# A change to a kernel

A Trainium2 kernel in raw Bass. Each change is traced through the code before it is run; then its result is given, and at the end why.

## The inputs

From the reference program:

~~~python
kernel_name = 'mk_adj_resnorm_d1_adj_r2_b98219'
_drawn_inputs = setup_inputs
def setup_inputs(seed: int=0):
    np.random.seed(seed)
    _w = jnp.asarray
    def _rec_inputs():
        import jax
        import jax.numpy as jnp
        _gk = jax.random.key(seed)
        x = -8.776e-05 + 1 * jax.random.normal(jax.random.fold_in(_gk, 1), (10000, 128), jnp.float32)
        _a = jax.random.bernoulli(jax.random.fold_in(_gk, 2), 0.0016, (10000, 10000))
        _a = jnp.logical_or(_a, jnp.eye(10000, dtype=bool))
        _af = _a.astype(jnp.float32)
        _af = _af * jax.random.uniform(jax.random.fold_in(_gk, 3), (10000, 10000), jnp.float32, 0.05, 1)
        adj = _af
        return (x, adj)
    x, adj = _rec_inputs()
    def _L0_gnn_setup():
        import jax, jax.numpy as jnp
        import numpy as np
        N_USER = 10000
        N_ITEM = 10000
        HID = 128
        key = jax.random.key(seed)
        k1, k2, k3, k4, k5, k6, k7 = jax.random.split(key, 7)
        scale = 1.0 / np.sqrt(HID)
        return {'user_feat': jax.random.normal(k1, (N_USER, HID), dtype=jnp.float32), 'item_feat': jax.random.normal(k2, (N_ITEM, HID), dtype=jnp.float32), 'adj': jax.random.uniform(k3, (N_USER, N_ITEM), dtype=jnp.float32), 'W_item': jax.random.uniform(k4, (HID, HID), dtype=jnp.float32, minval=-scale, maxval=scale), 'b_item': jax.random.uniform(k5, (HID,), dtype=jnp.float32, minval=-scale, maxval=scale), 'W_user': jax.random.uniform(k6, (HID, HID), dtype=jnp.float32, minval=-scale, maxval=scale), 'b_user': jax.random.uniform(k7, (HID,), dtype=jnp.float32, minval=-scale, maxval=scale)}
    _L0_gnn_all = _L0_gnn_setup()
    _L0_gnn_in = {k: v for k, v in _L0_gnn_all.items() if k in ('item_feat', 'W_item', 'b_item', 'W_user', 'b_user')}
    del _L0_gnn_all
    return {'x': x, 'adj': adj, 'L0_gnn_item_feat': _L0_gnn_in['item_feat'], 'L0_gnn_W_item': _L0_gnn_in['W_item'], 'L0_gnn_b_item': _L0_gnn_in['b_item'], 'L0_gnn_W_user': _L0_gnn_in['W_user'], 'L0_gnn_b_user': _L0_gnn_in['b_user']}
def setup_inputs(seed=0):
    import zlib
    import numpy as np
    out = dict(_drawn_inputs(seed))
    spreads = {}
    factors = {}
    for name, (base, spread) in spreads.items():
        noise = np.random.default_rng([zlib.crc32(name.encode()), seed]).standard_normal(out[name].shape)
        drawn = base * np.exp(spread * noise) if base else spread * noise
        out[name] = jnp.asarray(drawn.astype(out[name].dtype))
    for name, factor in factors.items():
        out[name] = (out[name] * factor).astype(out[name].dtype)
    return out
~~~

## The kernel

This version passes the check below. Parts that the changes do not touch are left out, as marked.

~~~python
from contextlib import ExitStack
from dataclasses import dataclass
import concourse.bass as bass
from concourse import mybir
F32 = mybir.dt.float32
F32R = mybir.dt.float32r
ALU = mybir.AluOpType
ACT = mybir.ActivationFunctionType
P = 128
SQ = 32
QUADS = P // SQ
BANDS = 512 // SQ
N_USER = 10000
N_ITEM = 10000
HID = 128
EPS = 1e-5
WIDE = 512
NARROW = N_USER % WIDE
GROUPS = N_USER // WIDE + 1
LOOP_PAIRS = (GROUPS - 4) // 2
BLOCKS = WIDE // P
FULL = N_ITEM // P
TAIL = N_ITEM - FULL * P
USER = FULL
PER_TILE = 4
TILES = (FULL + 2) // PER_TILE
LAST = TILES - 1
LAST_FULL = FULL - LAST * PER_TILE
NARROW_PER_TILE = PER_TILE * WIDE // NARROW
NARROW_TILES = (FULL + 2) // NARROW_PER_TILE + 1
AT_USER, AT_FULL = 1, 2
PACK_HI, PACK_LO, PACK_HI_AGAIN = 0, 32, 64
PACKS = (PACK_HI, PACK_LO, PACK_HI_AGAIN)
HALVES = ((0, 2), (2, PER_TILE))
STEPS = TILES + 1
ADJ_RING = 5
PART_RING = 4
H_PS_RING = 4
WARM = 5
OWN_SLOTS = 6
GUEST_FROM = 3
GUESTS = (ADJ_RING - GUEST_FROM) * PER_TILE
ITEM_SLOTS = OWN_SLOTS + GUESTS
ITEM_LOADS = ((0, 1), (1, 2), (2, 3), (3, 4), (4, 6), (6, 8), (8, 10), (10, 14), (14, 18), (18, 20))
FIRST_ITEMS = (0, P)
ITEM_RANGES = [(max(a * PER_TILE * P, P), min(b * PER_TILE * P, N_ITEM)) for a, b in ITEM_LOADS]
HALVES_BEFORE = 9
HIGH_HALF_AFTER = (11, 13)
LOW_HALF_AFTER = (13, 15)
EARLY_BLOCKS = 16
LATE_BLOCK_AFTER = {3: 16, 5: 17, 7: 18, 9: 19}
TAIL_AFTER_ADD = 16
POOL_LOWS = 9
LOW_BLOCKS_FROM = 4
@dataclass(frozen=True)
class EpilogueAt:
    relu: int
    add_x: int
    turn: int
    sums: int
    gather_sums: int
    total: int
    spread_mean: int
    square: int
    sum_squares: int
    gather_squares: int
    total_squares: int
    std: int
    rstd: int
    spread_rstd: int
BESIDE_WIDE = EpilogueAt(relu=4, add_x=5, turn=6, sums=7, gather_sums=8, total=9, spread_mean=10, square=12,
                         sum_squares=13, gather_squares=14, total_squares=15, std=15, rstd=16, spread_rstd=17)
BESIDE_NARROW = EpilogueAt(relu=4, add_x=5, turn=5, sums=5, gather_sums=6, total=6, spread_mean=7, square=9,
                           sum_squares=9, gather_squares=10, total_squares=10, std=11, rstd=11, spread_rstd=11)
LOAD_X_AT = 10
STORE_AT = 2
def later(g, n):
    return not isinstance(g, int) or g >= n
def narrow(g):
    return isinstance(g, int) and g == GROUPS - 1
def width(g):
    return NARROW if narrow(g) else WIDE
def tiles(g):
    return NARROW_TILES if narrow(g) else TILES
def last(g):
    return tiles(g) - 1
def tile_places(g, t):
    n = NARROW_PER_TILE if narrow(g) else PER_TILE
    return range(n) if t < last(g) else range(AT_FULL, AT_FULL + FULL - last(g) * n)
def epilogue_at(g):
    return BESIDE_NARROW if narrow(g) else BESIDE_WIDE
def tile_of(ring, slot, g):
    u = width(g)
    if u == WIDE:
        return ring[:, slot]
    flat = ring[:, slot].rearrange("p c u -> p (c u)")
    return flat[:, 0:NARROW_PER_TILE * u].rearrange("p (c u) -> p c u", u=u)
def blocks(g):
    return -(-width(g) // P)
def adj_count(g, t):
    return g * 16 * (TILES // ADJ_RING) + 16 * (t // ADJ_RING + 1)
def steps_to(g, t):
    if t < 0:
        return steps_to(g - 1, TILES + t)
    return g * STEPS + t + 2 + (1 if t == last(g) else 0)
def full_chunks(t):
    return PER_TILE if t < LAST else LAST_FULL
def chunk(g, t, c):
    n = NARROW_PER_TILE if narrow(g) else PER_TILE
    if t < last(g):
        return t * n + c
    return USER if c == AT_USER else t * n + c - AT_FULL
def parts(g, t):
    steps = steps_to(g, t)
    if t == last(g):
        return [(range(AT_USER, AT_FULL), steps - 1), (tile_places(g, t), steps)]
    if t == 0 and not later(g, 1):
        return [(range(*HALVES[0]), steps - 1), (range(*HALVES[1]), steps)]
    return [(tile_places(g, t), steps)]
def gnn_kernel(nc, adj_t, adj_tail, x_t, adj_narrow, tail_narrow, x_narrow, item_t, w_item_t, bias_w_user, out, out_last):
    with ExitStack() as ctx:
        def sb(name, shape, dt=F32):
            return ctx.enter_context(nc.sbuf_tensor(name, shape, dt))
        def psum(name, shape):
            return ctx.enter_context(nc.psum_tensor(name, shape, F32))
        def sem(name):
            return ctx.enter_context(nc.semaphore(name))
# ... lines 128 to 130 left out
        tail_in = sb("tail_in", [P, WIDE])
        tail_pack = sb("tail_pack", [P, WIDE], F32R)
        xg = sb("xg", [P, WIDE])
        h_hi = sb("h_hi", [P, USER + 1, HID], F32R)
        with nc.sbuf_tensor("h_full", [P, USER + 1, HID], F32) as h_full:
            pass
        h_lo = sb("h_lo", [P, USER + 1, HID], F32R)
        h_pack = sb("h_pack", [P, HID], F32R)
        h_tail = sb("h_tail", [P, HID])
        items = sb("items", [P, OWN_SLOTS, PER_TILE * P])
        w_item = sb("w_item", [P, HID])
        w_all = sb("w_all", [P, 2 * HID + 1])
        eps = sb("eps", [P, 1])
        ident = sb("ident", [P, P])
        part = sb("part", [P, BANDS])
        gathered = sb("gathered", [SQ, QUADS, BANDS])
        total = sb("total", [SQ, BANDS])
        std_32 = sb("std_32", [SQ, BANDS])
# ... lines 149 to 151 left out
        stats = sb("stats", [P, blocks(GROUPS - 1), 6])
        moments = sb("moments", [P, blocks(GROUPS - 1), 2])
        std = sb("std", [P, blocks(GROUPS - 1)])
        rstd = sb("rstd", [P, blocks(GROUPS - 1)])
        shift = sb("shift", [P, blocks(GROUPS - 1)])
        items_tail = sb("items_tail", [P, P])
        z_t = items[:, 0, :]
        z_b = items[:, 1, :].rearrange("p (n j) -> p n j", j=SQ)
        normed_last = items[:, 1, :].rearrange("p (b n) -> p b n", b=BLOCKS)
        centred = items[:, 2, :].rearrange("p (n j) -> p n j", j=SQ)
        squares = items[:, 3, :].rearrange("p (n j) -> p n j", j=SQ)
        bias_item = w_all[:, 0:HID]
        w_user = w_all[:, HID:2 * HID]
        bias_user = w_all[:, 2 * HID:2 * HID + 1]
        acc = [psum(f"acc{i}", [P, 512]) for i in range(2)]
        z_ps = psum("z_ps", [P, BLOCKS, HID])
        h_ps = [psum(f"h_ps{i}", [P, PER_TILE, HID]) for i in range(H_PS_RING)]
        adj_landed = [sem(f"adj_landed{i}") for i in range(ADJ_RING)]
        half_landed = sem("half_landed")
        item_landed = [sem(f"item_landed{i}") for i in range(len(ITEM_LOADS))]
        items_tail_made = sem("items_tail_made")
        tail_landed = sem("tail_landed")
        x_landed = sem("x_landed")
        w_item_landed = sem("w_item_landed")
        first_items_landed = sem("first_items_landed")
        weights_landed = sem("weights_landed")
        out_stored = sem("out_stored")
# ... lines 179 to 181 left out
        tail_in_zeroed = sem("tail_in_zeroed")
        pads_ready = sem("pads_ready")
        h_product = sem("h_product")
        h_full_made = sem("h_full_made")
# ... lines 186 to 188 left out
        h_lo_made = sem("h_lo_made")
        h_lo_made_dve = sem("h_lo_made_dve")
        h_pack_made = sem("h_pack_made")
        hi_made = sem("hi_made")
        lo_made = sem("lo_made")
        tile_done = sem("tile_done")
        relu_done = sem("relu_done")
        z_added = sem("z_added")
        z_turned = sem("z_turned")
        summed = sem("summed")
        gathered_in = sem("gathered_in")
        totalled = sem("totalled")
        mean_spread = sem("mean_spread")
# ... lines 202 to 210 left out
        shift_done = sem("shift_done")
        out_ready = sem("out_ready")
        def item_tiles(t, cols):
            at = t % ITEM_SLOTS
            if at < OWN_SLOTS:
                return items[:, :, :].rearrange("p s n -> p (s n)")[:, at * PER_TILE * P:at * PER_TILE * P + cols]
            slot, at = divmod(at - OWN_SLOTS, PER_TILE)
            return adj[:, GUEST_FROM + slot].rearrange("p c u -> p (c u)")[:, at * WIDE:at * WIDE + cols]
        def item_load(t):
            return [a <= t < b for a, b in ITEM_LOADS].index(True)
        def item_rows(first, end):
            return item_t[P * first:P * end].rearrange("(p n) -> p n", p=P)
        block = ctx.enter_context(nc.Block())
        @block.sync
        def _(sp):
            def load_items(n):
                a, b = ITEM_LOADS[n]
                if b > ITEM_SLOTS:
                    sp.wait_ge(h_product, b - ITEM_SLOTS)
                first, end = ITEM_RANGES[n]
                skip = first - a * PER_TILE * P
                slots = item_tiles(a, skip + end - first)
                sp.dma_start(slots[:, skip:], item_rows(first, end)).then_inc(item_landed[n], 16)
            def load_adj(g, t):
                if later(g, 1) or t >= ADJ_RING:
                    sp.wait_ge(lo_made, steps_to(g, t - ADJ_RING))
                elif t >= GUEST_FROM:
                    sp.wait_ge(h_product, OWN_SLOTS + (t - GUEST_FROM + 1) * PER_TILE)
                places = tile_places(g, t)
                k = chunk(g, t, places[0])
                u = width(g)
                tail_rows = adj_tail[g] if u == WIDE else tail_narrow
                first, n = P * k * u, len(places)
                rows = (adj_t[g] if u == WIDE else adj_narrow)[first:first + P * n * u]
                if t == last(g):
                    if not later(g, 1):
                        sp.wait_ge(tail_in_zeroed, 1)
                    for at in PACKS:
                        sp.dma_start(tail_in[at:at + TAIL, 0:u], tail_rows).then_inc(tail_landed, 16)
                sp.dma_start(tile_of(adj, t % ADJ_RING, g)[:, places[0]:places[-1] + 1, :],
                             rows.rearrange("(p c u) -> p c u", p=P, u=u)).then_inc(adj_landed[t % ADJ_RING], 16)
            def load_first_half(half):
                a, b = HALVES[half]
                rows = adj_t[0, 0:P * PER_TILE * WIDE].rearrange("(p c u) -> p c u", p=P, u=WIDE)
                sp.dma_start(adj[:, 0, a:b, :], rows[:, a:b, :]).then_inc(adj_landed[0] if half else half_landed, 16)
            def load_x(g):
                if later(g, 1):
                    sp.wait_ge(z_added, g)
                u = width(g)
                sp.dma_start(xg[:, 0:u], x_t[g] if u == WIDE else x_narrow).then_inc(x_landed, 16)
            def store(g):
                sp.wait_ge(out_ready, g + 1)
                if isinstance(g, int) and g == GROUPS - 1:
                    n = blocks(g)
                    sp.dma_start(out_last, normed_last[:, 0:n, :]).then_inc(out_stored, 16)
                else:
                    sp.dma_start(out[g], items[:, 1, :]).then_inc(out_stored, 16)
            def load_group(g):
                for t in range(tiles(g)):
                    if t == STORE_AT and later(g, 2):
                        store(g - 2)
                    if t == LOAD_X_AT:
                        load_x(g)
                    load_adj(g, t)
            sp.dma_start(w_item[:, :], w_item_t).then_inc(w_item_landed, 16)
            for n in range(len(ITEM_LOADS)):
                if n == HALVES_BEFORE:
                    load_first_half(0)
                    load_first_half(1)
                load_items(n)
            for t in range(1, TILES):
                if t == LOAD_X_AT:
                    load_x(0)
                load_adj(0, t)
            load_group(1)
            with sp.Fori(1, LOOP_PAIRS + 1) as i:
                load_group(2 * i)
                load_group(2 * i + 1)
# ... lines 289 to 291 left out
            store(GROUPS - 1)
            sp.wait_ge(out_stored, 16 * GROUPS)
        @block.tensor
        def _(pe):
            def warm_up():
                ones = nc.const_aps.tensor(1.0, [P, P], F32)
                for b in range(WARM):
                    nc.tensor.matmul(z_ps[:, b % BLOCKS, :], ones, ones, start=True, stop=True)
# ... lines 300 to 314 left out
            def tile_product(g, t, parity):
                s = t % PART_RING
                u = width(g)
                into = acc[parity][:, 0:u]
                high, low = tile_of(adj_hi, s, g), tile_of(adj_lo, s, g)
                for places, steps in parts(g, t):
                    pe.wait_ge(hi_made, steps)
                    for c in places:
                        k = chunk(g, t, c)
                        nc.tensor.matmul(into, h_hi[:, k, :], high[:, c, :], start=(k == 0), stop=False)
                        nc.tensor.matmul(into, h_lo[:, k, :], high[:, c, :], start=False, stop=False)
                    pe.wait_ge(lo_made, steps)
                    if t == last(g) and AT_USER in places:
                        nc.tensor.matmul(into, h_pack[:, :], tail_pack[:, 0:u], start=False, stop=False)
                    for c in places:
                        k = chunk(g, t, c)
                        mm = nc.tensor.matmul(into, h_hi[:, k, :], low[:, c, :], start=False, stop=(k == FULL - 1))
                mm.then_inc(tile_done, 1)
            def turn_back(g):
                pe.wait_ge(z_added, g + 1)
                for b in range(blocks(g)):
                    mm = nc.tensor.transpose(z_ps[:, b, :], z_t[:, b * P:b * P + P], ident[:, :])
                mm.then_inc(z_turned, 1)
            def group(g, parity):
                if later(g, 2):
                    pe.wait_ge(relu_done, g - 1)
                for t in range(tiles(g)):
                    tile_product(g, t, parity)
            warm_up()
            pe.wait_ge(w_item_landed, 16)
            for t in range(TILES):
                project_items(t)
            for t in range(TILES):
                if t == LAST:
                    pe.wait_ge(w_lo_made, 1)
                    pe.wait_ge(h_pack_made, 1)
                if t < POOL_LOWS:
                    pe.wait_ge(h_lo_made, t + 1)
                else:
                    pe.wait_ge(h_lo_made_dve, t + 1 - POOL_LOWS)
                tile_product(0, t, 0)
            pe.wait_ge(pads_ready, 1)
            group(1, 1)
            with pe.Fori(1, LOOP_PAIRS + 1) as i:
                group(2 * i, 0)
                group(2 * i + 1, 1)
            group(GROUPS - 2, 0)
            group(GROUPS - 1, 1)
            turn_back(GROUPS - 1)
        @block.scalar
        def _(act):
            def split_hi(g, t):
                a, s = t % ADJ_RING, t % PART_RING
                u = width(g)
                places = tile_places(g, t)
                into, source = tile_of(adj_hi, s, g), tile_of(adj, a, g)
                if later(g, 1) or t >= PART_RING:
                    act.wait_ge(tile_done, g * TILES + t - PART_RING + 1)
                if t == last(g):
                    act.wait_ge(tail_landed, 16 * len(PACKS) * (g + 1))
                    nc.scalar.copy(tail_pack[:, 0:u], tail_in[:, 0:u])
                    act.wait_ge(x_landed, 16 * (g + 1))
                    nc.scalar.copy(into[:, AT_USER, :], xg[:, 0:u]).then_inc(hi_made, 1)
                act.wait_ge(adj_landed[a], adj_count(g, t))
                nc.scalar.copy(into[:, places[0]:places[-1] + 1, :],
                               source[:, places[0]:places[-1] + 1, :]).then_inc(hi_made, 1)
            def split_hi_half(half):
                a, b = HALVES[half]
                act.wait_ge(adj_landed[0] if half else half_landed, 16)
                nc.scalar.copy(adj_hi[:, 0, a:b, :], adj[:, 0, a:b, :]).then_inc(hi_made, 1)
            def split_h(t):
                n = full_chunks(t)
                act.wait_ge(h_full_made, t + 1)
                if t == LAST:
                    nc.scalar.copy(h_pack[:, :], h_tail[:, :])
                k = t * PER_TILE
                nc.scalar.copy(h_hi[:, k:k + n, :], h_full[:, k:k + n, :]).then_inc(h_hi_made, 1)
            def relu(g, parity):
                act.wait_ge(tile_done, g * TILES + tiles(g))
                if later(g, 1):
                    act.wait_ge(z_turned, g)
                u = width(g)
                nc.scalar.activation(z_t[:, 0:u], acc[parity][:, 0:u], ACT.Relu,
                                     bias=bias_user).then_inc(relu_done, 1)
            def gather(n):
                act.wait_ge(summed, n)
                if later(n, 2):
                    act.wait_ge(totalled, n - 1)
                for q in range(QUADS):
                    ins = nc.scalar.copy(gathered[:, q, :], part[q * SQ:q * SQ + SQ, :])
                ins.then_inc(gathered_in, 1)
            def spread_mean(g):
                act.wait_ge(totalled, 2 * g + 1)
                if later(g, 1):
                    act.wait_ge(centred_made, g)
                for q in range(QUADS):
                    ins = nc.scalar.mul(minus_mean[q * SQ:q * SQ + SQ, :], total[:, :], -1.0 / HID)
                ins.then_inc(mean_spread, 1)
            def square(g):
                act.wait_ge(centred_made, g + 1)
                if later(g, 1):
                    act.wait_ge(summed, 2 * g)
                nc.scalar.activation(squares, centred, ACT.Square).then_inc(squared, 1)
            def deviation_32(g):
                act.wait_ge(totalled, 2 * g + 2)
                if later(g, 1):
                    act.wait_ge(rstd_32_done, g)
                nc.scalar.activation(std_32[:, :], total[:, :], ACT.Sqrt, bias=eps[0:SQ, 0:1],
                                     scale=1.0 / HID).then_inc(std_32_done, 1)
            def spread_rstd(g):
                act.wait_ge(rstd_32_done, g + 1)
                if later(g, 1):
                    act.wait_ge(out_ready, g)
                for q in range(QUADS):
                    ins = nc.scalar.copy(rstd_all[q * SQ:q * SQ + SQ, :], rstd_32[:, :])
                ins.then_inc(rstd_spread, 1)
            def deviation_last():
                act.wait_ge(moments_done, 1)
                nc.scalar.activation(std[:, :], moments[:, :, 1], ACT.Sqrt, bias=eps[:, 0:1]).then_inc(std_done, 1)
            def normalise_last(g):
                act.wait_ge(shift_done, 1)
                act.wait_ge(out_stored, 16 * g)
                for b in range(blocks(g)):
                    ins = nc.scalar.activation(normed_last[:, b, :], z_ps[:, b, :], ACT.Identity,
                                               bias=shift[:, b:b + 1], scale=rstd[:, b:b + 1])
                ins.then_inc(out_ready, 1)
            def group(g, parity):
                at = epilogue_at(g)
                for t in range(tiles(g)):
                    split_hi(g, t)
                    if t == at.relu:
                        relu(g - 1, 1 - parity)
                    if t == at.gather_sums:
                        gather(2 * (g - 1) + 1)
                    if t == at.spread_mean:
                        spread_mean(g - 1)
                    if t == at.square:
                        square(g - 1)
                    if t == at.gather_squares:
                        gather(2 * (g - 1) + 2)
                    if t == at.std:
                        deviation_32(g - 1)
                    if t == at.spread_rstd:
                        spread_rstd(g - 1)
            act.dma_start(item_tiles(0, P), item_rows(*FIRST_ITEMS)).then_inc(first_items_landed, 16)
            act.dma_start(w_all[:, :], bias_w_user).then_inc(weights_landed, 16)
            for t in range(EARLY_BLOCKS):
                split_h(t)
                if t in HIGH_HALF_AFTER:
                    split_hi_half(HIGH_HALF_AFTER.index(t))
            for t in range(1, TILES):
                if t == LAST:
                    act.wait_ge(weights_landed, 16)
                    nc.scalar.copy(h_hi[:, USER, :], w_user).then_inc(w_hi_made, 1)
                split_hi(0, t)
                if t in LATE_BLOCK_AFTER:
                    split_h(LATE_BLOCK_AFTER[t])
            act.wait_ge(pads_ready, 1)
            group(1, 1)
            with act.Fori(1, LOOP_PAIRS + 1) as i:
                group(2 * i, 0)
                group(2 * i + 1, 1)
            group(GROUPS - 2, 0)
            group(GROUPS - 1, 1)
            relu(GROUPS - 1, 1)
            deviation_last()
            normalise_last(GROUPS - 1)
        @block.gpsimd
        def _(pool):
            nc.gpsimd.memset(ident[:, :], 0.0).then_inc(ident_zeroed, 1)
            pool.wait_ge(ident_zeroed, 1)
            nc.gpsimd.affine_select(out=ident[:, :], in_=ident[:, :], compare_op=ALU.not_equal, fill=1.0,
                                    base=0, pattern=[[-1, P]], channel_multiplier=1).then_inc(ident_ready, 1)
            nc.gpsimd.memset(items_tail[:, :], 0.0).then_inc(items_tail_zeroed, 1)
            for t in range(POOL_LOWS):
                n = full_chunks(t)
                k = t * PER_TILE
                pool.wait_ge(h_hi_made, t + 1)
                nc.gpsimd.tensor_tensor(h_lo[:, k:k + n, :], h_full[:, k:k + n, :],
                                        h_hi[:, k:k + n, :].bitcast(F32), ALU.subtract).then_inc(h_lo_made, 1)
            again = slice(PACK_HI_AGAIN, PACK_HI_AGAIN + TAIL)
            pool.wait_ge(h_lo_made, POOL_LOWS)
            pool.wait_ge(h_hi_made, TILES)
            nc.gpsimd.tensor_tensor(h_pack[again, :], h_tail[again, :],
                                    h_pack[again, :].bitcast(F32), ALU.subtract).then_inc(h_pack_made, 1)
            pool.wait_ge(h_pack_made, 1)
            pool.wait_ge(w_hi_made, 1)
            nc.gpsimd.tensor_tensor(h_lo[:, USER, :], w_user, h_hi[:, USER, :].bitcast(F32),
                                    ALU.subtract).then_inc(w_lo_made, 1)
            def centre_and_scale(g):
                pool.wait_ge(z_turned, g + 1)
                pool.wait_ge(mean_spread, g + 1)
                if later(g, 1):
                    pool.wait_ge(out_ready, g)
                nc.gpsimd.tensor_tensor(centred, z_b, minus_mean[:, :, None].to_broadcast([P, BANDS, SQ]),
                                        ALU.add).then_inc(centred_made, 1)
                pool.wait_ge(centred_made, g + 1)
                pool.wait_ge(rstd_spread, g + 1)
                nc.gpsimd.tensor_tensor(z_b, centred, rstd_all[:, :, None].to_broadcast([P, BANDS, SQ]),
                                        ALU.mult).then_inc(out_ready, 1)
            centre_and_scale(0)
            with pool.Fori(1, LOOP_PAIRS + 1) as i:
                centre_and_scale(2 * i - 1)
                centre_and_scale(2 * i)
            centre_and_scale(GROUPS - 3)
            centre_and_scale(GROUPS - 2)
        @block.vector
        def _(dve):
            def add_item_bias(t):
                n = full_chunks(t)
                k = t * PER_TILE
                dve.wait_ge(h_product, t + 1)
                if t == LAST:
                    nc.vector.tensor_tensor(h_tail[:, :], h_ps[t % H_PS_RING][:, n, :], bias_item, ALU.add)
                nc.vector.tensor_tensor(h_full[:, k:k + n, :], h_ps[t % H_PS_RING][:, 0:n, :],
                                        bias_item[:, None, :].to_broadcast([P, n, HID]),
                                        ALU.add).then_inc(h_full_made, 1)
            def copy_items_tail():
                dve.wait_ge(items_tail_zeroed, 1)
                dve.wait_ge(item_landed[item_load(LAST)], 16)
                cols = (FULL - LAST * PER_TILE) * P
                landed = item_tiles(LAST, cols + TAIL)[:, cols:cols + TAIL]
                packs = items_tail[:, 0:len(PACKS) * PACK_LO].rearrange("p (n c) -> p n c", c=PACK_LO)[:, :, 0:TAIL]
                nc.vector.tensor_copy(packs, landed[:, None, :].to_broadcast([P, len(PACKS), TAIL])).then_inc(
                    items_tail_made, 1)
            def split_h_lo(t):
                n = full_chunks(t)
                k = t * PER_TILE
                dve.wait_ge(h_hi_made, t + 1)
                nc.vector.tensor_tensor(h_lo[:, k:k + n, :], h_full[:, k:k + n, :],
                                        h_hi[:, k:k + n, :].bitcast(F32), ALU.subtract).then_inc(h_lo_made_dve, 1)
            def split_lo(g, t):
                a, s = t % ADJ_RING, t % PART_RING
                u = width(g)
                places = tile_places(g, t)
                into, high, source = tile_of(adj_lo, s, g), tile_of(adj_hi, s, g), tile_of(adj, a, g)
                if t == last(g):
                    low = slice(PACK_LO, PACK_LO + TAIL)
                    dve.wait_ge(hi_made, steps_to(g, t) - 1)
                    nc.vector.tensor_tensor(tail_pack[low, 0:u], tail_in[low, 0:u],
                                            tail_pack[low, 0:u].bitcast(F32), ALU.subtract)
                    nc.vector.tensor_tensor(into[:, AT_USER, :], xg[:, 0:u], high[:, AT_USER, :].bitcast(F32),
                                            ALU.subtract).then_inc(lo_made, 1)
                dve.wait_ge(hi_made, steps_to(g, t))
                nc.vector.tensor_tensor(into[:, places[0]:places[-1] + 1, :], source[:, places[0]:places[-1] + 1, :],
                                        high[:, places[0]:places[-1] + 1, :].bitcast(F32),
                                        ALU.subtract).then_inc(lo_made, 1)
            def split_lo_half(half):
                a, b = HALVES[half]
                dve.wait_ge(hi_made, half + 1)
                nc.vector.tensor_tensor(adj_lo[:, 0, a:b, :], adj[:, 0, a:b, :],
                                        adj_hi[:, 0, a:b, :].bitcast(F32), ALU.subtract).then_inc(lo_made, 1)
            def add_x(g):
                dve.wait_ge(relu_done, g + 1)
                u = width(g)
                nc.vector.tensor_tensor(z_t[:, 0:u], z_t[:, 0:u], xg[:, 0:u], ALU.add).then_inc(z_added, 1)
            def turn(g):
                dve.wait_ge(z_added, g + 1)
                if later(g, 1):
                    dve.wait_ge(out_stored, 16 * g)
                nc.vector.transpose(items[:, 1, :], z_t).then_inc(z_turned, 1)
            def sum_bands(g):
                dve.wait_ge(z_turned, g + 1)
                if later(g, 1):
                    dve.wait_ge(gathered_in, 2 * g)
                nc.vector.tensor_reduce(part[:, :], z_b, mybir.AxisListType.X, ALU.add).then_inc(summed, 1)
            def sum_square_bands(g):
                dve.wait_ge(squared, g + 1)
                dve.wait_ge(gathered_in, 2 * g + 1)
                nc.vector.tensor_reduce(part[:, :], squares, mybir.AxisListType.X, ALU.add).then_inc(summed, 1)
            def total_sums(g):
                dve.wait_ge(gathered_in, 2 * g + 1)
                if later(g, 1):
                    dve.wait_ge(std_32_done, g)
                nc.vector.tensor_reduce(total[:, :], gathered[:, :, :].rearrange("p q n -> p n q"),
                                        mybir.AxisListType.X, ALU.add).then_inc(totalled, 1)
            def total_squares(g):
                dve.wait_ge(gathered_in, 2 * g + 2)
                dve.wait_ge(mean_spread, g + 1)
                nc.vector.tensor_reduce(total[:, :], gathered[:, :, :].rearrange("p q n -> p n q"),
                                        mybir.AxisListType.X, ALU.add).then_inc(totalled, 1)
            def reciprocal_32(g):
                dve.wait_ge(std_32_done, g + 1)
                if later(g, 1):
                    dve.wait_ge(rstd_spread, g)
                nc.vector.reciprocal(rstd_32[:, :], std_32[:, :]).then_inc(rstd_32_done, 1)
            def statistics_last(g):
                dve.wait_ge(z_turned, g + 1)
                for b in range(blocks(g)):
                    ins = nc.vector.bn_stats(stats[:, b, :], z_ps[:, b, :])
                ins.then_inc(stats_done, 1)
            def aggregate_last(g):
                dve.wait_ge(stats_done, 1)
                dve.nop(nofuse=True)
                for b in range(blocks(g)):
                    ins = nc.vector.bn_aggr(moments[:, b, :], stats[:, b, :])
                ins.then_inc(moments_done, 1)
            def reciprocal_last():
                dve.wait_ge(std_done, 1)
                nc.vector.reciprocal(rstd[:, :], std[:, :]).then_inc(rstd_done, 1)
            def mean_shift_last():
                dve.wait_ge(rstd_done, 1)
                nc.vector.scalar_tensor_tensor(out=shift[:, :], in0=moments[:, :, 0], scalar=-1.0,
                                               in1=rstd[:, :], op0=ALU.mult, op1=ALU.mult).then_inc(shift_done, 1)
            def group(g):
                at = epilogue_at(g)
                for t in range(tiles(g)):
                    split_lo(g, t)
                    if t == at.add_x:
                        add_x(g - 1)
                    if t == at.turn:
                        turn(g - 1)
                    if t == at.sums:
                        sum_bands(g - 1)
                    if t == at.total:
                        total_sums(g - 1)
                    if t == at.sum_squares:
                        sum_square_bands(g - 1)
                    if t == at.total_squares:
                        total_squares(g - 1)
                    if t == at.rstd:
                        reciprocal_32(g - 1)
            nc.vector.memset(tail_in[:, :], 0.0).then_inc(tail_in_zeroed, 1)
            nc.vector.memset(eps[:, :], EPS).then_inc(pads_ready, 1)
            dve.wait_ge(weights_landed, 16)
            for t in range(TILES):
                add_item_bias(t)
                if t == TAIL_AFTER_ADD:
                    copy_items_tail()
                if t in LOW_HALF_AFTER:
                    split_lo_half(LOW_HALF_AFTER.index(t))
            for t in range(1, TILES):
                split_lo(0, t)
                if t >= LOW_BLOCKS_FROM and POOL_LOWS + t - LOW_BLOCKS_FROM < TILES:
                    split_h_lo(POOL_LOWS + t - LOW_BLOCKS_FROM)
            group(1)
            with dve.Fori(1, LOOP_PAIRS + 1) as i:
                group(2 * i)
                group(2 * i + 1)
            group(GROUPS - 2)
            group(GROUPS - 1)
            add_x(GROUPS - 1)
            statistics_last(GROUPS - 1)
            aggregate_last(GROUPS - 1)
            reciprocal_last()
            mean_shift_last()
def kernel(x, adj, L0_gnn_item_feat, L0_gnn_W_item, L0_gnn_b_item, L0_gnn_W_user, L0_gnn_b_user):
    import numpy as np
    import concourse.bacc as bacc
    from concourse.bass_utils import run_bass_kernel_spmd
    full = FULL * P
    wide = N_USER - NARROW
    adj, x = np.asarray(adj), np.asarray(x)
    def in_tiles(chunks, per_tile):
        return np.concatenate([chunks[:, :, c:c + per_tile].reshape(len(chunks), -1)
                               for c in range(0, FULL, per_tile)], axis=1)
    items = np.asarray(L0_gnn_item_feat).T
    groups = adj[:wide].reshape(GROUPS - 1, WIDE, N_ITEM)
    arrays = {
        "adj_t": in_tiles(groups[:, :, :full].reshape(GROUPS - 1, WIDE, FULL, P).transpose(0, 3, 2, 1), PER_TILE),
        "adj_tail": np.ascontiguousarray(groups[:, :, full:].transpose(0, 2, 1)),
        "x_t": np.ascontiguousarray(x[:wide].reshape(GROUPS - 1, WIDE, HID).transpose(0, 2, 1)),
        "adj_narrow": in_tiles(adj[wide:, :full].reshape(1, NARROW, FULL, P).transpose(0, 3, 2, 1), NARROW_PER_TILE)[0],
        "tail_narrow": np.ascontiguousarray(adj[wide:, full:].T),
        "x_narrow": np.ascontiguousarray(x[wide:].T),
        "item_t": np.concatenate([items[:, a:b].ravel() for a, b in [FIRST_ITEMS, *ITEM_RANGES]]),
        "w_item_t": np.ascontiguousarray(np.asarray(L0_gnn_W_item).T),
        "bias_w_user": np.concatenate([np.broadcast_to(np.asarray(L0_gnn_b_item), (P, HID)),
                                       np.asarray(L0_gnn_W_user).T, np.asarray(L0_gnn_b_user)[:, None]], axis=1),
    }
    nc = bacc.Bacc("TRN2", target_bir_lowering=False, num_devices=1)
    args = [nc.dram_tensor(n, v.shape, mybir.dt.from_np(v.dtype), kind="ExternalInput").ap() for n, v in arrays.items()]
    out = nc.dram_tensor("out", (GROUPS - 1, P, WIDE), F32, kind="ExternalOutput").ap()
    out_last = nc.dram_tensor("out_last", (P, blocks(GROUPS - 1), HID), F32, kind="ExternalOutput").ap()
    gnn_kernel(nc, *args, out, out_last)
    r = run_bass_kernel_spmd(nc, [arrays], core_ids=[0])
    got = r.results[0]["out"].reshape(GROUPS - 1, QUADS, SQ, BANDS, SQ).transpose(0, 3, 2, 1, 4)
    last = r.results[0]["out_last"].transpose(1, 0, 2).reshape(-1, HID)[:NARROW]
    return np.concatenate([got.reshape(wide, HID), last])
~~~

## The check

Each version is built for the chip and then run in the instruction-level simulator with its race detector on. The run must end, and the outputs must be finite and agree with the reference within bounds. A version can fail by a data race, a semaphore race, a deadlock, NaN or inf, wrong values, a read of memory that it has not written, or a refusal by the build. The simulator fills memory that was never written with NaN and refuses most reads of bytes that still belong to an earlier tile. The race detector takes semaphore waits and drains, with what follows from them, as order. Queue order serves between TensorE's matmuls and transposes, except in the row-tile case below; on another engine it does not order a compute instruction's write after an earlier compute instruction's read, whatever the distance. It also counts as data races, when nothing orders them, two engines on one PSUM bank and 32-partition quadrant, reads included; two matmuls from different row tiles of one tiling mode into one bank and quadrant; and two Pool instructions in which different Q7 cores both read or both write the same 16 partitions, the cores being counted from each operand's start partition. A wait on an engine's compute instruction covers its earlier compute instructions. Most reads of SBUF or PSUM bytes last written under another tensor's name are refused, padding included.

## Change 1, to the kernel above

~~~diff
--- before.py
+++ after.py
@@ -54,8 +54,7 @@
 LOW_BLOCKS_FROM = 4
 @dataclass(frozen=True)
 class EpilogueAt:
-    relu: int
-    add_x: int
+    finish: int
     turn: int
     sums: int
     gather_sums: int
@@ -68,12 +67,18 @@
     std: int
     rstd: int
     spread_rstd: int
-BESIDE_WIDE = EpilogueAt(relu=4, add_x=5, turn=6, sums=7, gather_sums=8, total=9, spread_mean=10, square=12,
+BESIDE_WIDE = EpilogueAt(finish=4, turn=6, sums=7, gather_sums=8, total=9, spread_mean=10, square=12,
                          sum_squares=13, gather_squares=14, total_squares=15, std=15, rstd=16, spread_rstd=17)
-BESIDE_NARROW = EpilogueAt(relu=4, add_x=5, turn=5, sums=5, gather_sums=6, total=6, spread_mean=7, square=9,
+BESIDE_NARROW = EpilogueAt(finish=4, turn=5, sums=5, gather_sums=6, total=6, spread_mean=7, square=9,
                            sum_squares=9, gather_squares=10, total_squares=10, std=11, rstd=11, spread_rstd=11)
 LOAD_X_AT = 10
 STORE_AT = 2
+PIECES = ((0, P), (P, NARROW))
+PIECE_BLOCKS = ((0,), (1, 2))
+BIAS_ROW = TAIL
+PACKED_ROWS = TAIL + 1
+BIAS_ROWS = (PACK_HI + BIAS_ROW, PACK_HI_AGAIN + BIAS_ROW)
+BIAS_BEFORE = 6
 def later(g, n):
     return not isinstance(g, int) or g >= n
 def narrow(g):
@@ -117,7 +122,7 @@
     if t == 0 and not later(g, 1):
         return [(range(*HALVES[0]), steps - 1), (range(*HALVES[1]), steps)]
     return [(tile_places(g, t), steps)]
-def gnn_kernel(nc, adj_t, adj_tail, x_t, adj_narrow, tail_narrow, x_narrow, item_t, w_item_t, bias_w_user, out, out_last):
+def gnn_kernel(nc, adj_t, adj_tail, x_t, adj_narrow, tail_narrow, x_narrow, item_t, w_item_t, bias_w_user, b_user, out, out_last):
     with ExitStack() as ctx:
         def sb(name, shape, dt=F32):
             return ctx.enter_context(nc.sbuf_tensor(name, shape, dt))
@@ -139,7 +144,7 @@
         h_tail = sb("h_tail", [P, HID])
         items = sb("items", [P, OWN_SLOTS, PER_TILE * P])
         w_item = sb("w_item", [P, HID])
-        w_all = sb("w_all", [P, 2 * HID + 1])
+        w_all = sb("w_all", [P, 2 * HID])
         eps = sb("eps", [P, 1])
         ident = sb("ident", [P, P])
         part = sb("part", [P, BANDS])
@@ -157,15 +162,15 @@
         items_tail = sb("items_tail", [P, P])
         z_t = items[:, 0, :]
         z_b = items[:, 1, :].rearrange("p (n j) -> p n j", j=SQ)
-        normed_last = items[:, 1, :].rearrange("p (b n) -> p b n", b=BLOCKS)
+        normed_last = items[:, 4, :].rearrange("p (b n) -> p b n", b=BLOCKS)
         centred = items[:, 2, :].rearrange("p (n j) -> p n j", j=SQ)
         squares = items[:, 3, :].rearrange("p (n j) -> p n j", j=SQ)
         bias_item = w_all[:, 0:HID]
         w_user = w_all[:, HID:2 * HID]
-        bias_user = w_all[:, 2 * HID:2 * HID + 1]
         acc = [psum(f"acc{i}", [P, 512]) for i in range(2)]
         z_ps = psum("z_ps", [P, BLOCKS, HID])
         h_ps = [psum(f"h_ps{i}", [P, PER_TILE, HID]) for i in range(H_PS_RING)]
+        last_ps = [z_ps[:, 0, :], h_ps[0][:, 0, :], h_ps[1][:, 0, :]]
         adj_landed = [sem(f"adj_landed{i}") for i in range(ADJ_RING)]
         half_landed = sem("half_landed")
         item_landed = [sem(f"item_landed{i}") for i in range(len(ITEM_LOADS))]
@@ -192,7 +197,13 @@
         hi_made = sem("hi_made")
         lo_made = sem("lo_made")
         tile_done = sem("tile_done")
-        relu_done = sem("relu_done")
+        ones_made = sem("ones_made")
+        ones_landed = sem("ones_landed")
+        b_user_landed = sem("b_user_landed")
+        piece_done = sem("piece_done")
+        block_turned = sem("block_turned")
+        first_ready = sem("first_ready")
+        rest_ready = sem("rest_ready")
         z_added = sem("z_added")
         z_turned = sem("z_turned")
         summed = sem("summed")
@@ -256,14 +267,27 @@
             def load_x(g):
                 if later(g, 1):
                     sp.wait_ge(z_added, g)
+                else:
+                    sp.wait_ge(ones_landed, 16 * len(BIAS_ROWS))
                 u = width(g)
                 sp.dma_start(xg[:, 0:u], x_t[g] if u == WIDE else x_narrow).then_inc(x_landed, 16)
+            def load_ones():
+                sp.wait_ge(tail_in_zeroed, 1)
+                sp.wait_ge(ones_made, 1)
+                for row in BIAS_ROWS:
+                    sp.dma_start(tail_in[row:row + 1, :], xg[0:1, :]).then_inc(ones_landed, 16)
+            def load_b_user():
+                sp.wait_ge(h_full_made, TILES)
+                for row in BIAS_ROWS:
+                    sp.dma_start(h_tail[row:row + 1, :], b_user).then_inc(b_user_landed, 16)
             def store(g):
-                sp.wait_ge(out_ready, g + 1)
-                if isinstance(g, int) and g == GROUPS - 1:
+                if narrow(g):
+                    sp.wait_ge(first_ready, 1)
+                    sp.wait_ge(rest_ready, 1)
                     n = blocks(g)
                     sp.dma_start(out_last, normed_last[:, 0:n, :]).then_inc(out_stored, 16)
                 else:
+                    sp.wait_ge(out_ready, g + 1)
                     sp.dma_start(out[g], items[:, 1, :]).then_inc(out_stored, 16)
             def load_group(g):
                 for t in range(tiles(g)):
@@ -279,6 +303,9 @@
                     load_first_half(1)
                 load_items(n)
             for t in range(1, TILES):
+                if t == BIAS_BEFORE:
+                    load_ones()
+                    load_b_user()
                 if t == LOAD_X_AT:
                     load_x(0)
                 load_adj(0, t)
@@ -330,14 +357,14 @@
                         k = chunk(g, t, c)
                         mm = nc.tensor.matmul(into, h_hi[:, k, :], low[:, c, :], start=False, stop=(k == FULL - 1))
                 mm.then_inc(tile_done, 1)
-            def turn_back(g):
-                pe.wait_ge(z_added, g + 1)
-                for b in range(blocks(g)):
-                    mm = nc.tensor.transpose(z_ps[:, b, :], z_t[:, b * P:b * P + P], ident[:, :])
-                mm.then_inc(z_turned, 1)
+            def turn_back():
+                for p, bs in enumerate(PIECE_BLOCKS):
+                    pe.wait_ge(piece_done, p + 1)
+                    for b in bs:
+                        nc.tensor.transpose(last_ps[b], z_t[:, b * P:b * P + P], ident[:, :]).then_inc(block_turned, 1)
             def group(g, parity):
                 if later(g, 2):
-                    pe.wait_ge(relu_done, g - 1)
+                    pe.wait_ge(z_added, g - 1)
                 for t in range(tiles(g)):
                     tile_product(g, t, parity)
             warm_up()
@@ -360,7 +387,7 @@
                 group(2 * i + 1, 1)
             group(GROUPS - 2, 0)
             group(GROUPS - 1, 1)
-            turn_back(GROUPS - 1)
+            turn_back()
         @block.scalar
         def _(act):
             def split_hi(g, t):
@@ -386,16 +413,10 @@
                 n = full_chunks(t)
                 act.wait_ge(h_full_made, t + 1)
                 if t == LAST:
+                    act.wait_ge(b_user_landed, 16 * len(BIAS_ROWS))
                     nc.scalar.copy(h_pack[:, :], h_tail[:, :])
                 k = t * PER_TILE
                 nc.scalar.copy(h_hi[:, k:k + n, :], h_full[:, k:k + n, :]).then_inc(h_hi_made, 1)
-            def relu(g, parity):
-                act.wait_ge(tile_done, g * TILES + tiles(g))
-                if later(g, 1):
-                    act.wait_ge(z_turned, g)
-                u = width(g)
-                nc.scalar.activation(z_t[:, 0:u], acc[parity][:, 0:u], ACT.Relu,
-                                     bias=bias_user).then_inc(relu_done, 1)
             def gather(n):
                 act.wait_ge(summed, n)
                 if later(n, 2):
@@ -431,19 +452,14 @@
             def deviation_last():
                 act.wait_ge(moments_done, 1)
                 nc.scalar.activation(std[:, :], moments[:, :, 1], ACT.Sqrt, bias=eps[:, 0:1]).then_inc(std_done, 1)
-            def normalise_last(g):
+            def normalise_last():
                 act.wait_ge(shift_done, 1)
-                act.wait_ge(out_stored, 16 * g)
-                for b in range(blocks(g)):
-                    ins = nc.scalar.activation(normed_last[:, b, :], z_ps[:, b, :], ACT.Identity,
-                                               bias=shift[:, b:b + 1], scale=rstd[:, b:b + 1])
-                ins.then_inc(out_ready, 1)
-            def group(g, parity):
+                nc.scalar.activation(normed_last[:, 0, :], last_ps[0], ACT.Identity,
+                                     bias=shift[:, 0:1], scale=rstd[:, 0:1]).then_inc(first_ready, 1)
+            def group(g):
                 at = epilogue_at(g)
                 for t in range(tiles(g)):
                     split_hi(g, t)
-                    if t == at.relu:
-                        relu(g - 1, 1 - parity)
                     if t == at.gather_sums:
                         gather(2 * (g - 1) + 1)
                     if t == at.spread_mean:
@@ -470,15 +486,14 @@
                 if t in LATE_BLOCK_AFTER:
                     split_h(LATE_BLOCK_AFTER[t])
             act.wait_ge(pads_ready, 1)
-            group(1, 1)
+            group(1)
             with act.Fori(1, LOOP_PAIRS + 1) as i:
-                group(2 * i, 0)
-                group(2 * i + 1, 1)
-            group(GROUPS - 2, 0)
-            group(GROUPS - 1, 1)
-            relu(GROUPS - 1, 1)
+                group(2 * i)
+                group(2 * i + 1)
+            group(GROUPS - 2)
+            group(GROUPS - 1)
             deviation_last()
-            normalise_last(GROUPS - 1)
+            normalise_last()
         @block.gpsimd
         def _(pool):
             nc.gpsimd.memset(ident[:, :], 0.0).then_inc(ident_zeroed, 1)
@@ -492,7 +507,7 @@
                 pool.wait_ge(h_hi_made, t + 1)
                 nc.gpsimd.tensor_tensor(h_lo[:, k:k + n, :], h_full[:, k:k + n, :],
                                         h_hi[:, k:k + n, :].bitcast(F32), ALU.subtract).then_inc(h_lo_made, 1)
-            again = slice(PACK_HI_AGAIN, PACK_HI_AGAIN + TAIL)
+            again = slice(PACK_HI_AGAIN, PACK_HI_AGAIN + PACKED_ROWS)
             pool.wait_ge(h_lo_made, POOL_LOWS)
             pool.wait_ge(h_hi_made, TILES)
             nc.gpsimd.tensor_tensor(h_pack[again, :], h_tail[again, :],
@@ -564,10 +579,18 @@
                 dve.wait_ge(hi_made, half + 1)
                 nc.vector.tensor_tensor(adj_lo[:, 0, a:b, :], adj[:, 0, a:b, :],
                                         adj_hi[:, 0, a:b, :].bitcast(F32), ALU.subtract).then_inc(lo_made, 1)
-            def add_x(g):
-                dve.wait_ge(relu_done, g + 1)
-                u = width(g)
-                nc.vector.tensor_tensor(z_t[:, 0:u], z_t[:, 0:u], xg[:, 0:u], ALU.add).then_inc(z_added, 1)
+            def relu_and_add_x(g, parity):
+                dve.wait_ge(tile_done, g * TILES + tiles(g))
+                if later(g, 1):
+                    dve.wait_ge(z_turned, g)
+                nc.vector.scalar_tensor_tensor(out=z_t, in0=acc[parity][:, :], scalar=0.0, in1=xg[:, :],
+                                               op0=ALU.max, op1=ALU.add).then_inc(z_added, 1)
+            def finish_pieces(g, parity):
+                dve.wait_ge(tile_done, g * TILES + tiles(g))
+                dve.wait_ge(z_turned, g)
+                for a, b in PIECES:
+                    nc.vector.scalar_tensor_tensor(out=z_t[:, a:b], in0=acc[parity][:, a:b], scalar=0.0, in1=xg[:, a:b],
+                                                   op0=ALU.max, op1=ALU.add).then_inc(piece_done, 1)
             def turn(g):
                 dve.wait_ge(z_added, g + 1)
                 if later(g, 1):
@@ -599,9 +622,9 @@
                     dve.wait_ge(rstd_spread, g)
                 nc.vector.reciprocal(rstd_32[:, :], std_32[:, :]).then_inc(rstd_32_done, 1)
             def statistics_last(g):
-                dve.wait_ge(z_turned, g + 1)
                 for b in range(blocks(g)):
-                    ins = nc.vector.bn_stats(stats[:, b, :], z_ps[:, b, :])
+                    dve.wait_ge(block_turned, b + 1)
+                    ins = nc.vector.bn_stats(stats[:, b, :], last_ps[b])
                 ins.then_inc(stats_done, 1)
             def aggregate_last(g):
                 dve.wait_ge(stats_done, 1)
@@ -614,14 +637,19 @@
                 nc.vector.reciprocal(rstd[:, :], std[:, :]).then_inc(rstd_done, 1)
             def mean_shift_last():
                 dve.wait_ge(rstd_done, 1)
-                nc.vector.scalar_tensor_tensor(out=shift[:, :], in0=moments[:, :, 0], scalar=-1.0,
-                                               in1=rstd[:, :], op0=ALU.mult, op1=ALU.mult).then_inc(shift_done, 1)
-            def group(g):
+                nc.vector.scalar_tensor_tensor(out=shift[:, 0:1], in0=moments[:, 0, 0:1], scalar=-1.0,
+                                               in1=rstd[:, 0:1], op0=ALU.mult, op1=ALU.mult).then_inc(shift_done, 1)
+            def normalise_rest(g):
+                for b in range(1, blocks(g)):
+                    ins = nc.vector.tensor_scalar(normed_last[:, b, :], last_ps[b], moments[:, b, 0:1],
+                                                  rstd[:, b:b + 1], ALU.subtract, ALU.mult)
+                ins.then_inc(rest_ready, 1)
+            def group(g, parity):
                 at = epilogue_at(g)
                 for t in range(tiles(g)):
                     split_lo(g, t)
-                    if t == at.add_x:
-                        add_x(g - 1)
+                    if t == at.finish:
+                        relu_and_add_x(g - 1, 1 - parity)
                     if t == at.turn:
                         turn(g - 1)
                     if t == at.sums:
@@ -635,6 +663,7 @@
                     if t == at.rstd:
                         reciprocal_32(g - 1)
             nc.vector.memset(tail_in[:, :], 0.0).then_inc(tail_in_zeroed, 1)
+            nc.vector.memset(xg[0:1, :], 1.0).then_inc(ones_made, 1)
             nc.vector.memset(eps[:, :], EPS).then_inc(pads_ready, 1)
             dve.wait_ge(weights_landed, 16)
             for t in range(TILES):
@@ -647,17 +676,18 @@
                 split_lo(0, t)
                 if t >= LOW_BLOCKS_FROM and POOL_LOWS + t - LOW_BLOCKS_FROM < TILES:
                     split_h_lo(POOL_LOWS + t - LOW_BLOCKS_FROM)
-            group(1)
+            group(1, 1)
             with dve.Fori(1, LOOP_PAIRS + 1) as i:
-                group(2 * i)
-                group(2 * i + 1)
-            group(GROUPS - 2)
-            group(GROUPS - 1)
-            add_x(GROUPS - 1)
+                group(2 * i, 0)
+                group(2 * i + 1, 1)
+            group(GROUPS - 2, 0)
+            group(GROUPS - 1, 1)
+            finish_pieces(GROUPS - 1, 1)
             statistics_last(GROUPS - 1)
             aggregate_last(GROUPS - 1)
             reciprocal_last()
             mean_shift_last()
+            normalise_rest(GROUPS - 1)
 def kernel(x, adj, L0_gnn_item_feat, L0_gnn_W_item, L0_gnn_b_item, L0_gnn_W_user, L0_gnn_b_user):
     import numpy as np
     import concourse.bacc as bacc
@@ -680,7 +710,8 @@
         "item_t": np.concatenate([items[:, a:b].ravel() for a, b in [FIRST_ITEMS, *ITEM_RANGES]]),
         "w_item_t": np.ascontiguousarray(np.asarray(L0_gnn_W_item).T),
         "bias_w_user": np.concatenate([np.broadcast_to(np.asarray(L0_gnn_b_item), (P, HID)),
-                                       np.asarray(L0_gnn_W_user).T, np.asarray(L0_gnn_b_user)[:, None]], axis=1),
+                                       np.asarray(L0_gnn_W_user).T], axis=1),
+        "b_user": np.ascontiguousarray(np.asarray(L0_gnn_b_user)[None, :]),
     }
     nc = bacc.Bacc("TRN2", target_bir_lowering=False, num_devices=1)
     args = [nc.dram_tensor(n, v.shape, mybir.dt.from_np(v.dtype), kind="ExternalInput").ap() for n, v in arrays.items()]
~~~

### Trace

1. Hunks, in order.
- `EpilogueAt`: `relu` and `add_x` become `finish=4`. Constants added: `PIECES` (0–128, 128–272), `PIECE_BLOCKS`, `BIAS_ROWS` = (16, 80), `PACKED_ROWS` = 17, `BIAS_BEFORE` = 6.
- Signature and arrays: `b_user` [1,128] added; `w_all` shrinks to 256 columns.
- `normed_last` moves from `items` slot 1 to slot 4. `last_ps` = block 0 of `z_ps`, `h_ps[0]`, `h_ps[1]`.
- Semaphores: `relu_done` goes; seven arrive.
- SP: `load_ones`, `load_b_user`, a wait in `load_x(0)`, and a split of `store`.
- PE: `turn_back` by pieces; `group` waits on `z_added`.
- ACT: `relu` removed; `split_h(LAST)` waits on `b_user_landed`; `normalise_last` does block 0 only.
- Pool: 17 rows in `again`.
- DVE: `relu_and_add_x`, `finish_pieces`, per-block statistics, `normalise_rest`, memset of `xg[0:1]`.

2. Numbers: `NARROW` = 272, `GROUPS` = 20, `TILES` = 20, `NARROW_PER_TILE` = 7, `NARROW_TILES` = 12, `blocks(19)` = 3, `FULL` = 78, `TAIL` = 16, `LOOP_PAIRS` = 8.

3. Does the bias product have the right value? The tail matmul contracts `h_pack[:, :]` with `tail_pack[:, 0:u]`. The tail DMAs write rows 0–15, 32–47 and 64–79, so rows 16 and 80 of `tail_in` keep 1.0 through every group. ACT copies them into `tail_pack`, and the DVE correction touches only 32–47. `h_pack` row 16 is rounded `b_user`; row 80 becomes `b_user` minus that rounding, since `again` is 64–80. The sum is b[m] for each output partition m, where the old `bias=bias_user` put it. Rows 17–31, 48–63 and 81 upward meet zeros in `tail_in`. Both the wide and the narrow form read ones, because the ones DMA fills 512 columns.

4. Who orders the ones? DVE memsets `tail_in` and `xg[0:1, :]`; SP waits `tail_in_zeroed` and `ones_made`, then issues two DMAs. `load_x(0)` waits `ones_landed` 32, the full count of both, before overwriting `xg`. The tail DMAs at t=19 follow that wait, so ACT's `tail_landed` wait carries the ones as well.

5. Who orders `b_user`? DVE writes all of `h_tail` just before its twentieth `h_full_made`; SP waits `h_full_made` 20 and writes rows 16 and 80. ACT waits `b_user_landed` 32 before copying `h_tail`. Pool reads it after `h_hi_made` 20, an ACT instruction behind that wait. Both accesses are ordered.

6. Can the new SP wait close a cycle? It stands before `load_adj(0, 6)`. `h_full_made` 20 needs all twenty DVE adds, and with them `split_lo_half` at 13 and 15. Those need `hi_made` 1 and 2 from ACT after `split_h(11)` and `split_h(13)`, with half tiles already queued. All item loads precede the adjacency loop. `load_adj(0, 3)` and `(0, 4)` need `h_product` 10 and 14; `(0, 5)` needs `lo_made` 2, made at DVE t=15. `project_items` is partly left out; the printed lines give its consumers no dependence on tiles 6 and later. `split_h(19)` stands after ACT's t=9, whose tiles SP issues after the bias load. The bias wait depends on none of them, so no cycle forms.

7. Pool with 17 rows: cores are counted from the start partition, so core 1 takes partition 80, which core 5 serves in a full instruction. Is an unordered pair left? `pool.wait_ge(h_lo_made, POOL_LOWS)` stands before it and `pool.wait_ge(h_pack_made, 1)` after it. Closed.

8. `acc` ring. Group 1: DVE t=4 waits `tile_done` 20 and reads `acc[0]` while PE writes `acc[1]`; `z_added` = 1. PE group 2 waits `z_added` 1 before rewriting `acc[0]`. Middle, i=4: `group(8, 0)` reads `acc[1]` for group 7, waits `tile_done` 160 and `z_turned` 7, and gives `z_added` 8; PE group 9 waits 8. Group 19 reads `acc[0]` for group 18 at count 380. The last wait is 380+12 = 392, the total. Each `acc` is a full bank, so the reader and PE never share one.

9. `z_t` and `xg`. Turn g-1 supplies `z_turned` g before the next `z_t` write. `load_x(g)` at t=10 waits `z_added` g, produced at t=4 of the same group; that DVE instruction follows both `split_lo`'s read of `xg` and its wait for ACT's copy. For g=0, `z_t` overlays item data; `tile_done` 20 covers PE's item reads.

10. Waits removed from ACT with `relu`: `tile_done` and `z_turned`. `square` has `centred_made` and `summed`, `gather` has `summed` and `totalled`, `spread_mean` has `totalled` and `centred_made`. Pool's rewrite of `centred` waits `mean_spread` g+1, later on ACT than `square(g-1)`. The old waits carried nothing else here.

11. The tail. `finish_pieces(19, 1)` waits `z_turned` 19, supplied by turns 0–18. Piece 1 permits block 0; piece 2 permits blocks 1 and 2. Block 2 reads `z_t` columns 256–383, of which 272–383 are finite group 18 values, written under `items` and dropped on the host. PE's read of 0–127 is disjoint from DVE's write of 128–271.

12. Bank conflict in the tail? `bn_stats` on block 0 reads the `z_ps` bank while PE writes `h_ps[0]`, then `h_ps[1]`: three banks. Block b is read after `block_turned` b+1; the TensorE page says matmuls complete in program order. Second piece: DVE reads `acc[1]`, PE writes `z_ps`. Later ACT reads `z_ps` and DVE reads `h_ps[0]` and `h_ps[1]`. No bank is shared.

13. Operands. `scalar_tensor_tensor` has one PSUM input and `xg` in SBUF; `tensor_scalar` has one PSUM stream and two fp32 [P,1] scalars. `moments` reach the later DVE reads through `moments_done`, ACT and `std_done`; `rstd` through `rstd_done`. `shift` is written and read only in column 0. Block 0 gets z·rstd − mean·rstd, the others (z − mean)·rstd, which agree.

14. `normed_last` in slot 4: item tiles 4 and 18 lived there, PE's reads are long past, and no wide store reads the slot. Dropping ACT's `out_stored` wait is therefore harmless. Store 19 waits both `first_ready` and `rest_ready`, covering all three blocks. `out_ready` ends at 19, as many as the wide stores need. Lines 289–291 are left out, the call for group 18's store presumably among them; the final wait needs 320, the sum of all stores.

15. No fault was found. The riskiest new access is the `h_tail` DMA with ACT's copy behind it, closed by `sp.wait_ge(h_full_made, TILES)` and `act.wait_ge(b_user_landed, 16 * len(BIAS_ROWS))`; the split PSUM tail comes next, closed by separate banks and `block_turned`. The forecast is a pass, with the residual risk in unprinted lines.

Verdict before the run: it passes the check (chance of passing: 90 in 100).

### Result

The version passed the check. It also gave the right result on a Trainium2 chip.

## Why change 1 passed

A near version failed with a semaphore race:

~~~text
SemaphoreRace: Activation (I-3240) increments semaphore 161:out_ready from 19 to 20 and is not ordered after SP (I-619)'s wait for it >= 19, which can be met by Pool (I-3319) (incremented it to 19) and also by this update: on hardware the wait may pass after either.
~~~

From that version to this one:

~~~diff
--- before.py
+++ after.py
@@ -203,4 +203,5 @@
         piece_done = sem("piece_done")
         block_turned = sem("block_turned")
+        first_ready = sem("first_ready")
         rest_ready = sem("rest_ready")
         z_added = sem("z_added")
@@ -281,10 +282,11 @@
                     sp.dma_start(h_tail[row:row + 1, :], b_user).then_inc(b_user_landed, 16)
             def store(g):
-                sp.wait_ge(out_ready, g + 1)
-                if isinstance(g, int) and g == GROUPS - 1:
+                if narrow(g):
+                    sp.wait_ge(first_ready, 1)
                     sp.wait_ge(rest_ready, 1)
                     n = blocks(g)
                     sp.dma_start(out_last, normed_last[:, 0:n, :]).then_inc(out_stored, 16)
                 else:
+                    sp.wait_ge(out_ready, g + 1)
                     sp.dma_start(out[g], items[:, 1, :]).then_inc(out_stored, 16)
             def load_group(g):
@@ -454,5 +456,5 @@
                 act.wait_ge(shift_done, 1)
                 nc.scalar.activation(normed_last[:, 0, :], last_ps[0], ACT.Identity,
-                                     bias=shift[:, 0:1], scale=rstd[:, 0:1]).then_inc(out_ready, 1)
+                                     bias=shift[:, 0:1], scale=rstd[:, 0:1]).then_inc(first_ready, 1)
             def group(g):
                 at = epilogue_at(g)
~~~

The weakest place is the completion signal of ACT's tail. Change 1 moves `normed_last` to `items` slot 4 and drops `act.wait_ge(out_stored, 16 * g)`. In the earlier kernel that wait (304 for g = 19) held ACT's `out_ready` increment until all nineteen wide stores had landed, so after SP's wait for 19.

The near version signalled ACT's block with `.then_inc(out_ready, 1)` and had no such wait. Its message names the result: Activation's update is not ordered after SP's wait for `out_ready` >= 19, which Pool's update is meant to meet. Nothing printed makes `normalise_last` wait for Pool's nineteenth increment, so ACT's could come first. `store(18)` could then read `items[:, 1, :]` before Pool had scaled it; that outcome was not run on a chip.

Here ACT increments `first_ready`, and only the narrow store waits for it, together with `rest_ready`. `out_ready` belongs to Pool alone, with 19 increments for 19 wide stores. The deciding rule is that an increment able to meet another's wait must be ordered after that wait or after the increments the wait counts.

The trace in hindsight. Step 14 came nearest: "`out_ready` ends at 19" is right, one increment for each wide group, and the narrow store waits on the two new semaphores. Step 14's "therefore harmless" is incomplete, however: it rests on slot 4 alone, while the dropped wait had also ordered ACT's `out_ready` increment, and only `first_ready` makes its loss safe. Step 15 ranked the `h_tail` DMA as riskiest and passed over this. Recounted, 160, 380, 392 and 320 hold. Step 6 leaned on the partly left-out `project_items`, step 14 on the left-out store calls; the pass settles both in the simulator, and the chip run gave the right result.

To carry over. When a change drops a wait because its buffer moved, check whether that wait also ordered a semaphore increment, and whether an increment from another engine can now meet an earlier threshold on a shared semaphore.
